# A change to a kernel

A Trainium2 kernel in raw Bass. Each change is traced through the code before it is run; then its result is given, and at the end why.

## The inputs

From the reference program:

~~~python
kernel_name = 'mk_adj_preln_d2_adj_r2_79a6ce'
~~~

The reference program's inputs, by name, type and shape:

~~~text
x: float32 [4096, 128]
adj: float32 [4096, 4096]
L0_gnn_W0: float32 [128, 128]
L0_gnn_b0: float32 [128]
L0_gnn_W1: float32 [128, 128]
L0_gnn_b1: float32 [128]
L1_gnn_W: float32 [128, 128]
L1_gnn_b: float32 [128]
~~~

## The kernel

This version passes the check below. Parts that the changes do not touch are left out, as marked.

~~~python
from contextlib import ExitStack
import concourse.bass as bass
from concourse import mybir
ALU = mybir.AluOpType
ACT = mybir.ActivationFunctionType
AX_X = mybir.AxisListType.X
F32 = mybir.dt.float32
F32R = mybir.dt.float32r
U8 = mybir.dt.uint8
U16 = mybir.dt.uint16
I32 = mybir.dt.int32
P = 128
EPS_LN = 1e-5
TINY = 2.0 ** -100
SAFE_SCORE = 60.0
def build(nc, x, adj, W0, b0, W1, b1, Wg, bg, out):
    N, E = x.shape
    assert E == P
    BW = 512
    NB = N // BW
    NJ = N // P
    RT = BW // P
    UNITS = NJ // 2
    CC = 1024
    NC = N // CC
    LOADS = NJ * NC
    CHUNKS, NATS, LEAD = 3, 2, 6
    SCALE = float(E) ** -0.5
    SLOTS = 4
    W = E + 1
# ... lines 31 to 34 left out
    hiT_dram = nc.dram_tensor("hiT_scratch", [P, N], F32, kind="Internal").ap()
    loT_dram = nc.dram_tensor("loT_scratch", [P, N], F32, kind="Internal").ap()
    x1_dram = nc.dram_tensor("x1_scratch", [P, NJ, P], F32, kind="Internal").ap()
    with ExitStack() as ctx:
        base = -(-nc.sbuf_base // 32) * 32
        at = {"next": base}
        SIZE = {F32: 4, F32R: 4, U8: 1, U16: 2, I32: 4}
# ... lines 42 to 66 left out
        minus_half, _, _ = place("minus_half", [P, NJ], F32)
# ... lines 68 to 102 left out
        x_in, _, _ = place("x_in", [P, NJ, P], F32, offset=adjT_at + 7 * blk)
        h_in, _, _ = place("h_in", [P, NJ, P], F32, offset=adjT_at + 6 * blk)
# ... lines 105 to 110 left out
        x_mv, _, o = place("x_mv", [P, NJ, 2], F32, offset=o)
        x_var, _, o = place("x_var", [P, NJ], F32, offset=o)
        x_rstd, _, o = place("x_rstd", [P, NJ], F32, offset=o)
# ... lines 114 to 120 left out
        def bank(name, shape):
            return ctx.enter_context(nc.psum_tensor(name, shape, F32))
        pS = bank("pS", [P, 2, 2, BW])
        pAcc = bank("pAcc", [P, 2, BW])
        pTurn = bank("pTurn", [P, BW])
        pMisc = bank("pMisc", [P, BW])
        def sem(name):
            return ctx.enter_context(nc.semaphore(name))
        def each(name, count):
            return [sem(f"{name}{k}") for k in range(count)]
        x_loaded, w_loaded, bias_loaded, col0_loaded = each("x_loaded", NJ // RT), sem("w_loaded"), sem("bias_loaded"), sem("col0_loaded")
        zeroed, consts_ready, node_ready = sem("zeroed"), sem("consts_ready"), sem("node_ready")
        x_stats_made, x_means_made, x_var_ready = sem("x_stats_made"), sem("x_means_made"), sem("x_var_ready")
        x_rstd_ready, h_ready = sem("x_rstd_ready"), sem("h_ready")
        w_turned, w_high_ready, w_low_ready = sem("w_turned"), sem("w_high_ready"), sem("w_low_ready")
        h_turned, high_ready, low_ready = sem("h_turned"), sem("high_ready"), sem("low_ready")
        col0_step, col0_counted, col0_total, nf_ready, rows_ready = (sem("col0_step"), sem("col0_counted"), sem("col0_total"),
                                                                     sem("nf_ready"), sem("rows_ready"))
        feat_made, feat_ready, feat_totalled = each("feat_made", 2), each("feat_ready", 2), each("feat_totalled", 2)
# ... lines 140 to 143 left out
        acc_kept, epi_step = each("acc_kept", 2), each("epi_step", 2)
        h1_turned, h1_high, h1_low, h1_stored = sem("h1_turned"), sem("h1_high"), sem("h1_low"), sem("h1_stored")
# ... lines 146 to 156 left out
        wide_by_dve, wide_by_act, adj_used = sem("wide_by_dve"), sem("wide_by_act"), sem("adj_used")
        agg_kept, res_made, res_ready, res_stored = sem("agg_kept"), sem("res_made"), sem("res_ready"), each("res_stored", 2)
        GROUPS = NJ // RT
        EPI = (7, 5)
        KEEP, PROJECT, FINISH = 11, 16, 22
        PROJECT_FIRST, FINISH_FIRST = 4, 9
        def wait(eng, s, value):
            if value > 0:
                eng.wait_ge(s, value)
        def load_of(k):
            b, c, tt = k // UNITS, k % UNITS // RT, k % RT
            return b, c, tt
        def group_bank(grp):
            return pS[:, (grp // 2) % 2, grp % 2, :]
        def feat_bank(L, grp):
            return pMisc[:, :] if L == 0 else (pMisc[:, :], pTurn[:, :], pMisc[:, :], pAcc[:, 0, :])[grp] if grp < 4 else pAcc[:, 1 - grp % 2, :]
        def adj_unit(b, u):
            return adjT[:, b, u, :].bitcast(U8).rearrange("p (i a) -> p a i", a=2)
        def adj_tile(b, t):
            return adj_unit(b, t // 2)[:, t % 2, :]
        def casts_before(g):
            return min(4 + g + min(g, LEAD - 4), LOADS)
        LATE = NJ - RT
        AGG = [(b, t) for b in range(2) for t in range(LATE)] + [(b, t) for b in range(2) for t in range(LATE, NJ)]
        AGG += [(b, t) for b in range(2, NB) for t in range(NJ)]
        AGG_AT = {bt: k for k, bt in enumerate(AGG)}
        def wide_on_act(k):
            return k % 3 != 2 if k < LATE else k % 2 == 1
        def wide_before(k):
            by_act = sum(wide_on_act(kk) for kk in range(k))
            return by_act, k - by_act
        def split_at(u):
            return u // 2 - 1 if u % 2 == 1 and u >= 3 else None
        def agg_bank(b):
            return pS[:, 0, b % 2, :]
        def project_bank(b, t):
            return pTurn if b == NB - 1 and t >= RT // 2 else pMisc
        def agg_done(b):
            return AGG_AT[b, NJ - 1] + 1
        def second_attention(eng, plain, guarded):
            eng.wait_ge(range_known, 1)
            safe = eng.value_load(all_safe[0:1, 0:1], min_val=0, max_val=1)
            with eng.If(safe == 1):
                plain()
            with eng.Else():
                guarded()
            eng.end_ifs()
# ... lines 204 to 207 left out
            def load_adj(k):
                b, c, tt = load_of(k)
                t = RT * b + tt
                wait(sp, cast_done, k - CHUNKS + 1)
                sp.dma_start(chunk[:, k % CHUNKS, :], adj_rows[t // 2, t % 2, :, c * CC:(c + 1) * CC])\
                    .then_inc(chunk_loaded[k % CHUNKS], 16)
            def turn_adj(k):
                b, c, tt = load_of(k)
                sp.wait_ge(cast_done, k + 1)
                if k == 5 * UNITS:
                    sp.wait_ge(rows_ready, 1)
                    sp.wait_ge(feat_ready[0], GROUPS)
                sp.dma_start_transpose(adjT[:, b, RT * c:RT * (c + 1), tt * P:(tt + 1) * P], nat[:, k % NATS, :].bitcast(U16))\
                    .then_inc(mask_landed[tt], 16)
            def store_h1(b):
                cols = slice(b * BW, (b + 1) * BW)
                sp.wait_ge(h1_high, b + 1)
                sp.dma_start(hiT_dram[:, cols], highT[:, :].bitcast(F32)).then_inc(h1_stored, 16)
                sp.wait_ge(h1_low, b + 1)
                sp.dma_start(loT_dram[:, cols], lowT[:, :].bitcast(F32)).then_inc(h1_stored, 16)
            def load_rows(grp):
                sp.dma_start(x_in[:, RT * grp:RT * (grp + 1), :].rearrange("p (m a) d -> p m (a d)", a=2),
                             x_rows[:, RT // 2 * grp:RT // 2 * (grp + 1), :]).then_inc(x_loaded[grp], 16)
# ... lines 231 to 254 left out
            def load_x(b):
                if b == 0:
                    sp.wait_ge(feat_ready[1], GROUPS)
                    sp.wait_ge(cast_done, LOADS)
                wait(sp, x1_stored, 16 * b)
                wait(sp, z_ready, b)
                sp.dma_start(x_block[:, :, :].rearrange("p (m a) d -> p m (a d)", a=2), x_rows[:, 2 * b:2 * b + 2, :])\
                    .then_inc(x_block_loaded, 16)
            def store_x1(b):
                sp.wait_ge(x1_made, b + 1)
                sp.dma_start(x1_dram[:, RT * b:RT * (b + 1), :], x_block[:, :, :]).then_inc(x1_stored, 16)
# ... lines 266 to 285 left out
        def _(pool):
            nc.gpsimd.memset(ident[:, :], 0.0).then_inc(zeroed, 1)
            nc.gpsimd.memset(ones[:, :], 1.0).then_inc(consts_ready, 1)
            pool.wait_ge(zeroed, 1)
            nc.gpsimd.affine_select(out=ident[:, :], in_=ident[:, :], compare_op=ALU.not_equal, fill=1.0, base=0,
                                    pattern=[[-1, P]], channel_multiplier=1).then_inc(consts_ready, 1)
            nc.gpsimd.iota(node[:, :], pattern=[[2 * P, UNITS], [1, 2]], base=0, channel_multiplier=2).then_inc(node_ready, 1)
            pool.dma_start(col0[:, :], adj[:, 0:1].rearrange("(p t) a -> p (t a)", p=P)).then_inc(col0_loaded, 16)
            nc.gpsimd.memset(minus_half[:, :], -0.5).then_inc(consts_ready, 1)
            nc.gpsimd.memset(feat[:, :, E:W], 1.0).then_inc(feat_ones, 1)
            nc.gpsimd.memset(tiny_row[:, E:W], N * TINY).then_inc(consts_ready, 1)
            pool.wait_ge(feat_ones, 1)
            pool.wait_ge(consts_ready, 4)
            def x_normal(grp):
                tiles = slice(RT * grp, RT * (grp + 1))
                pool.wait_ge(x_var_ready, grp + 1)
                nc.gpsimd.tensor_tensor(x_rstd[:, tiles], x_var[:, tiles], minus_half[:, tiles], ALU.pow).then_inc(x_rstd_ready, 1)
                pool.wait_ge(x_rstd_ready, grp + 1)
                for t in range(RT * grp, RT * (grp + 1)):
                    last = nc.gpsimd.tensor_scalar(h_in[:, t, :], x_in[:, t, :], x_mv[:, t, 0:1], x_rstd[:, t:t + 1],
                                                   ALU.subtract, ALU.mult)
                last.then_inc(h_ready, 1)
            def add_total(L, grp):
                wait(pool, feat_totalled[L], grp - 1)
                before = feat[:, 0:RT, 0:E] if grp == 1 else feat_total[:, :, :]
                nc.gpsimd.tensor_tensor(feat_total[:, :, :], before, feat[:, RT * grp:RT * (grp + 1), 0:E], ALU.add)\
                    .then_inc(feat_totalled[L], 1)
            def root_x1(b):
                pool.wait_ge(x1_var, b + 1)
                wait(pool, shift_ready, b)
                nc.gpsimd.tensor_tensor(rstd[:, :], var_eps[:, :], minus_half[:, 0:RT], ALU.pow).then_inc(x1_rstd, 1)
            def plain():
                for b in range(NB - 1):
                    root_x1(b)
            def guarded():
                for b in range(NB):
                    pool.wait_ge(row_max_step, (b + 1) * UNITS * 2)
                    nc.gpsimd.partition_all_reduce(max_all, row_max, P, bass.bass_isa.ReduceOp.max).then_inc(max_spread, 1)
                    if b < NB - 1:
                        root_x1(b)
            for grp in range(4):
                x_normal(grp)
            for grp in range(1, GROUPS):
                pool.wait_ge(feat_ready[0], grp + 1)
                add_total(0, grp)
                if grp + 3 < GROUPS:
                    x_normal(grp + 3)
            pool.wait_ge(deg_ready, 1)
            nc.gpsimd.tensor_tensor(dinv[:, :], deg[:, :], minus_half[:, :], ALU.pow).then_inc(dinv_ready, 1)
            pool.wait_ge(feat_ready[1], GROUPS)
            pool.wait_ge(epi_step[0], NB * EPI[0])
            for grp in range(1, GROUPS):
                add_total(1, grp)
            second_attention(pool, plain, guarded)
            root_x1(NB - 1)
            pool.wait_ge(x1_loaded, 16)
            pool.wait_ge(bg_loaded, 16)
            for b in range(NB):
                rows = x1[:, RT * b:RT * (b + 1), :]
# ... lines 345 to 347 left out
        def _(act):
            for k, w in enumerate((W0, W1, Wg)):
                act.dma_start(w_in[:, k, :], w).then_inc(w_loaded, 16)
            def cast_adj(k):
                b, c, tt = load_of(k)
                t = RT * b + tt
                act.wait_ge(chunk_loaded[k % CHUNKS], 16 * (k // CHUNKS + 1))
                if k >= NATS:
                    act.wait_ge(mask_landed[(k - NATS) % RT], 16 * ((k - NATS) // RT + 1))
                nc.scalar.activation(nat[:, k % NATS, :], chunk[:, k % CHUNKS, :], ACT.Copy,
                                     accum_out=deg_part[:, t, c:c + 1]).then_inc(cast_done, 1)
            def high_of_x(grp):
                act.wait_ge(h_turned, grp + 1)
                nc.scalar.activation(high[:, grp * BW:(grp + 1) * BW], pTurn[:, :], ACT.Relu).then_inc(high_ready, 1)
            act.wait_ge(w_turned, 3)
            nc.scalar.activation(W0T_high[:, :], pMisc[:, 0:P], ACT.Copy).then_inc(w_high_ready, 1)
            nc.scalar.activation(W1T_high[:, :], pMisc[:, P:2 * P], ACT.Copy).then_inc(w_high_ready, 1)
            nc.scalar.activation(WgT[:, :], pMisc[:, 2 * P:3 * P], ACT.Copy).then_inc(w_high_ready, 1)
            cast_adj(0)
            high_of_x(0)
            cast_adj(1)
            high_of_x(1)
            cast_adj(2)
            cast_adj(3)
            def keep_acc(L, b):
                act.wait_ge(prob_used[L], (b + 1) * UNITS)
                if L == 0:
                    wait(act, h1_stored, 32 * b)
                    wait(act, h1_low, b)
                else:
                    wait(act, x1_made, b)
                nc.scalar.activation(mixed[:, :, :].rearrange("p (k t) d -> p k (t d)", k=2), pAcc[:, :, 0:2 * W],
                                     ACT.Copy).then_inc(acc_kept[L], 1)
            def high_of_h1(b):
                act.wait_ge(h1_turned, b + 1)
                act.wait_ge(epi_step[0], b * EPI[0] + 6)
                if b == NB - 1:
                    act.wait_ge(scores_ready[0], NB * UNITS)
                dst = highT[:, :] if b < NB - 1 else high[:, b * BW:(b + 1) * BW]
                nc.scalar.activation(dst, pTurn[:, :], ACT.Copy).then_inc(h1_high, 1)
            def high_of_z(grp):
                act.wait_ge(z_ready, grp + 1)
                act.wait_ge(scores_ready[1], (NB - 1) * UNITS + min((RT // 2) * (grp + 1), UNITS))
                tiles = slice(RT * grp, RT * (grp + 1))
                nc.scalar.activation(z_high[:, tiles, :], z[:, tiles, :], ACT.Relu).then_inc(z_high_ready, 1)
            def attention(L):
                for b in range(NB):
                    for u in range(UNITS):
                        g = b * UNITS + u
                        if L == 1 and g < 2:
                            act.wait_ge(early_scores, g + 1)
                        else:
                            act.wait_ge(scores_ready[L], g + 1)
                        wait(act, prob_used[L], g - 1)
                        nc.scalar.activation(prob[:, u % 2, :, :], pS[:, u % 2, :, :], ACT.Exp,
                                             scale=SCALE).then_inc(exp_ready[L], 1)
                        if u == 0 and b > 0:
                            keep_acc(L, b - 1)
                        if L == 0 and b == 0 and u % 2 == 1 and u // 2 + 2 < GROUPS:
                            high_of_x(u // 2 + 2)
                        if L == 0:
                            for k in range(casts_before(g), casts_before(g + 1)):
                                cast_adj(k)
                        if L == 0 and b > 0 and u == 6:
                            high_of_h1(b - 1)
                        if L == 1 and b == NB - 1 and split_at(u) is not None:
                            high_of_z(split_at(u))
# ... lines 415 to 417 left out
            def guarded():
                for b in range(NB):
                    for u in range(UNITS):
                        act.wait_ge(shifted, b * UNITS + u + 1)
                        nc.scalar.activation(scan, scan, ACT.Exp, scale=SCALE).then_inc(exp_ready[1], 1)
                    if b < NB - 1:
                        keep_acc(1, b)
                for grp in range(GROUPS - 1):
                    high_of_z(grp)
# ... lines 427 to 435 left out
            def keep_agg(b, half=None):
                act.wait_ge(adj_used, agg_done(b))
                wait(act, res_made, b)
                cols = slice(0, BW) if half is None else slice(half * BW // 2, (half + 1) * BW // 2)
                nc.scalar.activation(aggT[:, cols], agg_bank(b)[:, cols], ACT.Copy).then_inc(agg_kept, 1)
# ... lines 441 to 457 left out
        def _(dve):
            def x_variances(grp):
                tiles = range(RT * grp, RT * (grp + 1))
                dve.wait_ge(x_loaded[grp], 16)
                for t in tiles:
                    last = nc.vector.bn_stats(x_stats[:, t, :], x_in[:, t, :])
                last.then_inc(x_stats_made, 1)
                dve.wait_ge(x_stats_made, grp + 1)
                for t in tiles:
                    last = nc.vector.bn_aggr(x_mv[:, t, :], x_stats[:, t, :])
                last.then_inc(x_means_made, 1)
                dve.wait_ge(x_means_made, grp + 1)
                sl = slice(tiles[0], tiles[-1] + 1)
                nc.vector.tensor_scalar(x_var[:, sl], x_mv[:, sl, 1], EPS_LN, None, ALU.add).then_inc(x_var_ready, 1)
            def low_of_x(grp):
                cols = slice(grp * BW, (grp + 1) * BW)
                dve.wait_ge(high_ready, grp + 1)
                nc.vector.scalar_tensor_tensor(out=low[:, cols], in0=pTurn[:, :], scalar=0.0,
                                               in1=high[:, cols].bitcast(F32), op0=ALU.max,
                                               op1=ALU.subtract).then_inc(low_ready, 1)
            def keep_feat(L, grp):
                dve.wait_ge(feat_made[L], grp + 1)
                row = bias0 if L == 0 else bias1
                nc.vector.tensor_tensor(feat[:, RT * grp:RT * (grp + 1), 0:E],
                                        feat_bank(L, grp).rearrange("p (t d) -> p t d", t=RT),
                                        row[:, :].rearrange("p (a d) -> p a d", a=1).broadcast_to([P, RT, P]),
                                        ALU.add).then_inc(feat_ready[L], 1)
            def count_rows(step):
                if step == 0:
                    dve.wait_ge(col0_loaded, 16)
# ... lines 488 to 492 left out
                else:
                    dve.wait_ge(col0_total, 1)
                    nc.vector.tensor_copy(nf_rows[:, :], pMisc[:, 3 * P:3 * P + 1]).then_inc(nf_ready, 1)
                    dve.wait_ge(nf_ready, 1)
                    dve.wait_ge(col0_step, 2)
                    nc.vector.tensor_scalar(attends[:, :], node_f[:, :], nf_rows[:, 0:1], None, ALU.is_ge).then_inc(col0_step, 1)
                    dve.wait_ge(col0_step, 3)
                    nc.vector.tensor_scalar(keeps[:, :], attends[:, :], -0.5, 1.0, ALU.mult, ALU.add).then_inc(rows_ready, 1)
            def prepare_at(u):
                if u % 2 == 0 and u // 2 + 3 < GROUPS:
                    x_variances(u // 2 + 3)
                if u % 2 == 1 and u // 2 + 2 < GROUPS:
                    low_of_x(u // 2 + 2)
                if u % 2 == 1 and u // 2 + 1 < GROUPS:
                    keep_feat(0, u // 2 + 1)
                if u == 12:
                    count_rows(0)
                if u == 14:
                    count_rows(1)
                if u == 15:
                    tiny(0)
            x_variances(0)
            x_variances(1)
            dve.wait_ge(w_high_ready, 3)
            nc.vector.tensor_tensor(W0T_low[:, :], pMisc[:, 0:P], W0T_high[:, :].bitcast(F32), ALU.subtract)\
                .then_inc(w_low_ready, 1)
            nc.vector.tensor_tensor(W1T_low[:, :], pMisc[:, P:2 * P], W1T_high[:, :].bitcast(F32), ALU.subtract)\
                .then_inc(w_low_ready, 1)
            low_of_x(0)
            x_variances(2)
            low_of_x(1)
            dve.wait_ge(bias_loaded, 32)
            dve.wait_ge(feat_ones, 1)
            dve.wait_ge(consts_ready, 4)
            keep_feat(0, 0)
            def tiny(L):
                dve.wait_ge(tiny_made[L], 1)
                nc.vector.tensor_scalar(tiny_row[:, 0:E], pMisc[:, 0:E], TINY, None, ALU.mult).then_inc(tiny_ready[L], 1)
            def epilogue(L, b, step):
                s = epi_step[L]
                done = b * EPI[L]
                tiles = slice(RT * b, RT * (b + 1))
                rows = mixed[:, :, 0:E]
                if step == 0:
                    dve.wait_ge(acc_kept[L], b + 1)
                    dve.wait_ge(tiny_ready[L], 1)
                    dve.wait_ge(rows_ready, 1)
                    nc.vector.tensor_tensor(mixed[:, :, :], mixed[:, :, :],
                                            tiny_row[:, :].rearrange("p (a d) -> p a d", a=1).broadcast_to([P, RT, W]),
                                            ALU.add).then_inc(s, 1)
                elif step == 1:
                    dve.wait_ge(s, done + 1)
                    nc.vector.reciprocal(rec[:, :], mixed[:, :, E]).then_inc(s, 1)
                elif step == 2:
                    dve.wait_ge(s, done + 2)
                    nc.vector.tensor_tensor(share[:, :], rec[:, :], attends[:, tiles], ALU.mult).then_inc(s, 1)
                elif step == 3:
                    dve.wait_ge(s, done + 3)
                    for t in range(RT):
                        last = nc.vector.scalar_tensor_tensor(out=mixed[:, t, 0:E], in0=mixed[:, t, 0:E],
                                                              scalar=share[:, t:t + 1], in1=feat[:, RT * b + t, 0:E],
                                                              op0=ALU.mult, op1=ALU.add)
                    last.then_inc(s, 1)
                elif step == 4:
                    dve.wait_ge(s, done + 4)
                    nc.vector.scalar_tensor_tensor(
                        out=rows, in0=rows, scalar=0.0,
                        in1=keeps[:, tiles].rearrange("p (t a) -> p t a", a=1).broadcast_to([P, RT, E]),
                        op0=ALU.max, op1=ALU.mult).then_inc(s, 1)
            def norms(b, step):
                if step == 0:
                    dve.wait_ge(epi_step[0], b * EPI[0] + 5)
                    wait(dve, h1_stored, 32 * b)
                    nc.vector.tensor_tensor(square[:, :, :], mixed[:, :, 0:E], mixed[:, :, 0:E], ALU.mult)\
                        .then_inc(epi_step[0], 1)
                else:
                    dve.wait_ge(epi_step[0], b * EPI[0] + 6)
                    nc.vector.tensor_reduce(norm[:, RT * b:RT * (b + 1)], square[:, :, :], AX_X, ALU.add)\
                        .then_inc(epi_step[0], 1)
            def low_of_h1(b):
                dve.wait_ge(h1_high, b + 1)
                cols = slice(b * BW, (b + 1) * BW)
                part_high, part_low = (highT[:, :], lowT[:, :]) if b < NB - 1 else (high[:, cols], low[:, cols])
                nc.vector.tensor_tensor(part_low, pTurn[:, :], part_high.bitcast(F32), ALU.subtract).then_inc(h1_low, 1)
            def residual(b):
                dve.wait_ge(epi_step[1], b * EPI[1] + 5)
                dve.wait_ge(x_block_loaded, 16 * (b + 1))
                nc.vector.tensor_tensor(x_block[:, :, :], x_block[:, :, :], mixed[:, :, 0:E], ALU.add).then_inc(x1_made, 1)
            def statistics(b):
                dve.wait_ge(x1_made, b + 1)
                for t in range(RT):
                    last = nc.vector.bn_stats(stats[:, t, :], x_block[:, t, :])
                last.then_inc(x1_stats, 1)
            def means(b):
                dve.wait_ge(x1_stats, b + 1)
                for t in range(RT):
                    last = nc.vector.bn_aggr(mean_var[:, t, :], stats[:, t, :])
                last.then_inc(x1_means, 1)
            def variances(b):
                dve.wait_ge(x1_means, b + 1)
                nc.vector.tensor_scalar(var_eps[:, :], mean_var[:, :, 1], EPS_LN, None, ALU.add).then_inc(x1_var, 1)
            def scales(b):
                dve.wait_ge(x1_rstd, b + 1)
                dve.wait_ge(dinv_ready, 1)
                nc.vector.tensor_tensor(row_scale[:, :], rstd[:, :], dinv[:, RT * b:RT * (b + 1)], ALU.mult)\
                    .then_inc(scale_ready, 1)
            def shifts(b):
                dve.wait_ge(scale_ready, b + 1)
                nc.vector.scalar_tensor_tensor(out=row_shift[:, :], in0=mean_var[:, :, 0], scalar=-1.0, in1=row_scale[:, :],
                                               op0=ALU.mult, op1=ALU.mult).then_inc(shift_ready, 1)
            def normal(b):
                dve.wait_ge(shift_ready, b + 1)
                for t in range(RT):
                    last = nc.vector.tensor_scalar(z[:, RT * b + t, :], x_block[:, t, :], row_scale[:, t:t + 1],
                                                   row_shift[:, t:t + 1], ALU.mult, ALU.add)
                last.then_inc(z_ready, 1)
            def add_self_loops(b):
                for t in range(RT):
                    diag = adj_tile(b, RT * b + t)[:, t * P:(t + 1) * P]
                    last = nc.vector.tensor_tensor(diag, diag, ident[:, :], ALU.add)
                last.then_inc(self_loops, 1)
# ... lines 614 to 626 left out
            def second_epilogue_at(b, u):
# ... lines 628 to 638 left out
                elif u == 5:
                    means(b)
                    variances(b)
                elif u == 10:
                    scales(b)
                    shifts(b)
                elif u == 11:
                    normal(b)
            def low_of_z(grp):
                dve.wait_ge(z_high_ready, grp + 1)
                tiles = slice(RT * grp, RT * (grp + 1))
                nc.vector.scalar_tensor_tensor(out=z_low[:, tiles, :], in0=z[:, tiles, :], scalar=0.0,
                                               in1=z_high[:, tiles, :].bitcast(F32), op0=ALU.max,
                                               op1=ALU.subtract).then_inc(z_low_ready, 1)
            def attention(L):
                for b in range(NB):
                    for u in range(UNITS):
                        g = b * UNITS + u
                        if L == 0 and u % RT == 0:
                            for tt in range(RT):
                                dve.wait_ge(mask_landed[tt], 16 * (g // RT + 1))
                        pr = prob[:, u % 2, :, :]
                        dve.wait_ge(exp_ready[L], g + 1)
                        nc.vector.tensor_tensor(pr, pr, adj_unit(b, u), ALU.mult).then_inc(prob_ready[L], 1)
                        if L == 0 and b == 0:
                            prepare_at(u)
                        if L == 1 and b == 0 and u == 10:
                            tiny(L)
                        if b > 0:
                            (first_epilogue_at if L == 0 else second_epilogue_at)(b - 1, u)
                        if L == 1 and b == NB - 1 and split_at(u) is not None:
                            low_of_z(split_at(u))
            attention(0)
            dve.wait_ge(prob_used[0], NB * UNITS)
            last = NB - 1
            for step in range(4):
                epilogue(0, last, step)
            keep_feat(1, 0)
            epilogue(0, last, 4)
            norms(last, 0)
            norms(last, 1)
            keep_feat(1, 1)
            dve.wait_ge(epi_step[0], NB * EPI[0])
            nc.vector.tensor_reduce(largest[:, :], norm[:, :], AX_X, ALU.max).then_inc(norm_top, 1)
            keep_feat(1, 2)
            low_of_h1(last)
            for grp in range(3, 6):
                keep_feat(1, grp)
            dve.wait_ge(norm_turned, 1)
            nc.vector.tensor_reduce(top[:, :], pMisc[0:1, P:2 * P], AX_X, ALU.max).then_inc(norm_row, 1)
            dve.wait_ge(norm_row, 1)
            nc.vector.tensor_scalar(all_safe[:, :], top[:, :], SAFE_SCORE / SCALE, None, ALU.is_le).then_inc(range_known, 1)
            keep_feat(1, 6)
            keep_feat(1, 7)
            dve.wait_ge(cast_done, LOADS)
            nc.vector.tensor_reduce(deg[:, :], deg_part[:, :, :], AX_X, ALU.add).then_inc(deg_summed, 1)
            dve.wait_ge(deg_summed, 1)
            nc.vector.tensor_scalar(deg[:, :], deg[:, :], 1.0, None, ALU.add).then_inc(deg_ready, 1)
            def guarded():
                tiny(1)
                for b in range(NB):
                    for u in range(UNITS):
                        g = b * UNITS + u
                        dve.wait_ge(scan_scores, g + 1)
                        if u == 0:
                            wait(dve, prob_used[1], b * UNITS)
                        wait(dve, row_max_step, 2 * g)
                        nc.vector.tensor_tensor(scan, pS[:, u % 2, :, :], adj_unit(b, u), ALU.mult).then_inc(masked, 1)
                        dve.wait_ge(masked, g + 1)
                        if u == 0:
                            wait(dve, max_spread, b)
                            nc.vector.tensor_copy(row_max, scan[:, 0, :]).then_inc(row_max_step, 1)
                        else:
                            nc.vector.tensor_tensor(row_max, row_max, scan[:, 0, :], ALU.max).then_inc(row_max_step, 1)
                        dve.wait_ge(row_max_step, 2 * g + 1)
                        nc.vector.tensor_tensor(row_max, row_max, scan[:, 1, :], ALU.max).then_inc(row_max_step, 1)
                    dve.wait_ge(max_spread, b + 1)
                    for u in range(UNITS):
                        g = b * UNITS + u
                        dve.wait_ge(scores_ready[1], g + 1)
                        wait(dve, prob_used[1], g)
                        for h in range(2):
                            last = nc.vector.tensor_tensor(scan[:, h, :], pS[:, u % 2, h, :], max_all, ALU.subtract)
                        last.then_inc(shifted, 1)
                        dve.wait_ge(exp_ready[1], g + 1)
                        nc.vector.scalar_tensor_tensor(out=scan, in0=scan, scalar=3e38, in1=adj_unit(b, u),
                                                       op0=ALU.min, op1=ALU.mult).then_inc(prob_ready[1], 1)
                    if b < NB - 1:
                        for u in range(UNITS):
                            second_epilogue_at(b, u)
                for grp in range(GROUPS - 1):
                    low_of_z(grp)
# ... lines 731 to 782 left out
        def _(pe):
            def product3(dst, a_high, a_low, b_high, b_low):
                nc.tensor.matmul(dst, a_high, b_high, start=True, stop=False)
                nc.tensor.matmul(dst, a_high, b_low, start=False, stop=False)
                return nc.tensor.matmul(dst, a_low, b_high, start=False, stop=True)
            def turn_h(grp):
                pe.wait_ge(h_ready, grp + 1)
                wait(pe, low_ready, grp)
                for t in range(4):
                    mm = nc.tensor.transpose(pTurn[:, t * P:(t + 1) * P], h_in[:, 4 * grp + t, :], ident[:, :])
                mm.then_inc(h_turned, 1)
            def make_feat(L, grp):
                if L == 0:
                    pe.wait_ge(low_ready, grp + 1)
                elif grp < NB - 1:
                    pe.wait_ge(h1_loaded[grp], 32)
                else:
                    pe.wait_ge(h1_low, NB)
                if L == 0:
                    wait(pe, feat_ready[0], grp - 0)
                else:
                    if grp == 3:
                        pe.wait_ge(acc_kept[0], NB)
                    wait(pe, feat_ready[1], grp - 1)
                WT_high, WT_low = (W0T_high, W0T_low) if L == 0 else (W1T_high, W1T_low)
                for t in range(4):
                    cols = slice((RT * grp + t) * P, (RT * grp + t + 1) * P)
                    mm = product3(feat_bank(L, grp)[:, t * P:(t + 1) * P], high[:, cols], low[:, cols],
                                  WT_high[:, :], WT_low[:, :])
                mm.then_inc(feat_made[L], 1)
            def sum_feat(L):
                pe.wait_ge(feat_totalled[L], GROUPS - 1)
                if L == 0:
                    pe.wait_ge(nf_ready, 1)
                for t in range(RT):
                    mm = nc.tensor.matmul(pMisc[:, 0:E], ones[:, :], feat_total[:, t, :], start=(t == 0), stop=(t == RT - 1))
                mm.then_inc(tiny_made[L], 1)
            pe.wait_ge(consts_ready, 4)
            pe.wait_ge(w_loaded, 48)
            for k in range(3):
                nc.tensor.transpose(pMisc[:, k * P:(k + 1) * P], w_in[:, k, :], ident[:, :]).then_inc(w_turned, 1)
            turn_h(0)
            turn_h(1)
            def unit_scores(b, u):
                rows = slice(b * BW, (b + 1) * BW)
                for h in range(2):
                    cols = slice((2 * u + h) * P, (2 * u + h + 1) * P)
                    mm = product3(pS[:, u % 2, h, :], high[:, cols], low[:, cols], high[:, rows], low[:, rows])
                return mm
            def first_scores(g):
                pe.wait_ge(h1_loaded[0], 32)
                unit_scores(0, g).then_inc(early_scores, 1)
            def scores(L, g):
                wait(pe, exp_ready[L], g - 1)
                if L == 0 and g < UNITS and g % 2 == 0:
                    pe.wait_ge(low_ready, g // 2 + 1)
                unit_scores(g // UNITS, g % UNITS).then_inc(scores_ready[L], 3 if L == 1 and g == 2 else 1)
            def mix(L, b, u, buf):
                pe.wait_ge(prob_ready[L], b * UNITS + u + 1)
                if u == 0:
                    wait(pe, acc_kept[L], b)
                if L == 0 and b == 0 and u % 2 == 0:
                    pe.wait_ge(feat_ready[0], u // 2 + 1)
                for h in range(2):
                    first, last = u == 0 and h == 0, u == UNITS - 1 and h == 1
                    for t in range(RT):
                        mm = nc.tensor.matmul(pAcc[:, t // 2, (t % 2) * W:(t % 2 + 1) * W],
                                              prob[:, buf, h, t * P:(t + 1) * P], feat[:, 2 * u + h, :],
                                              start=(first and t % 2 == 0), stop=(last and t % 2 == 1),
                                              skip_group_check=True)
                mm.then_inc(prob_used[L], 1)
            def turn_h1(b):
                pe.wait_ge(epi_step[0], b * EPI[0] + 5)
                wait(pe, h1_low, b)
                if b == NB - 1:
                    pe.wait_ge(feat_ready[1], 2)
                for t in range(RT):
                    mm = nc.tensor.transpose(pTurn[:, t * P:(t + 1) * P], mixed[:, t, 0:E], ident[:, :])
                mm.then_inc(h1_turned, 1)
            def prepare_at(u):
                if u % 2 == 0 and u // 2 + 2 < GROUPS:
                    turn_h(u // 2 + 2)
                if u % 2 == 1 and u // 2 + 1 < GROUPS:
                    make_feat(0, u // 2 + 1)
                if u == 14:
                    pe.wait_ge(col0_counted, 1)
                    pe.wait_ge(feat_ready[0], GROUPS)
                    nc.tensor.matmul(pMisc[:, 3 * P:3 * P + 1], ones[:, :], col0_sum[:, :], start=True, stop=True)\
                        .then_inc(col0_total, 1)
                if u == 15:
                    sum_feat(0)
            def attention(L):
                if L == 0:
                    scores(L, 0)
                if L == 0:
                    pe.wait_ge(w_low_ready, 2)
                    make_feat(0, 0)
                for b in range(NB):
                    for u in range(UNITS):
                        g = b * UNITS + u
                        if g + 1 < NB * UNITS and (L == 0 or g > 0):
                            scores(L, g + 1)
                        if L == 0 and b == 0:
                            prepare_at(u)
                        if L == 1 and b == 0 and u == 8:
                            sum_feat(L)
                        if L == 0 and b > 0 and u == 5:
                            turn_h1(b - 1)
                        mix(L, b, u, u % 2)
            def guarded():
                sum_feat(1)
                for b in range(NB):
                    for u in range(UNITS):
                        g = b * UNITS + u
                        if u < 2:
                            wait(pe, shifted, b * UNITS)
                        else:
                            pe.wait_ge(masked, g - 1)
                        unit_scores(b, u).then_inc(scan_scores, 1)
                    pe.wait_ge(max_spread, b + 1)
                    for u in range(UNITS):
                        if u >= 2:
                            pe.wait_ge(shifted, b * UNITS + u - 1)
                        unit_scores(b, u).then_inc(scores_ready[1], 1)
                        mix(1, b, u, 0)
            attention(0)
            make_feat(1, 0)
            make_feat(1, 1)
            pe.wait_ge(exp_ready[0], NB * UNITS)
            first_scores(0)
            make_feat(1, 2)
            make_feat(1, 3)
            turn_h1(NB - 1)
            make_feat(1, 4)
            make_feat(1, 5)
            first_scores(1)
            pe.wait_ge(norm_top, 1)
            pe.wait_ge(feat_ready[1], 3)
            nc.tensor.transpose(pMisc[0:1, P:2 * P], largest[:, :], ident[:, :]).then_inc(norm_turned, 1)
            make_feat(1, 6)
            make_feat(1, 7)
            pe.wait_ge(feat_ready[1], GROUPS)
            second_attention(pe, lambda: attention(1), guarded)
            def project(b, tiles=range(RT)):
                pe.wait_ge(agg_kept, b + 1 + (b == NB - 1 and tiles[0] > 0))
                wait(pe, res_ready, b)
                for t in tiles:
                    mm = nc.tensor.matmul(project_bank(b, t)[:, t * P:(t + 1) * P], aggT[:, t * P:(t + 1) * P], WgT[:, :],
                                          start=True, stop=True)
                mm.then_inc(res_made, 1)
            pe.wait_ge(exp_ready[1], NB * UNITS)
            for k, (b, t) in enumerate(AGG):
# ... lines 935 to 941 left out
                if t == 0:
                    wait(pe, agg_kept, b - 1)
                nc.tensor.matmul(agg_bank(b), z_high[:, t, :], adj_wide[:, k % SLOTS, :], start=(t == 0), stop=False)
                nc.tensor.matmul(agg_bank(b), z_low[:, t, :], adj_wide[:, k % SLOTS, :], start=False,
# ... lines 946 to 952 left out
_INS = ['x', 'adj', 'L0_gnn_W0', 'L0_gnn_b0', 'L0_gnn_W1', 'L0_gnn_b1', 'L1_gnn_W', 'L1_gnn_b']
_OUTS = [((4096, 128), 'float32')]
def kernel(**inputs):
# ... lines 956 to 961 left out
    for name in _INS:
        a = _np.ascontiguousarray(inputs[name])
        arrays[f"in_{name}_dram"] = a
        args.append(nc.dram_tensor(f"in_{name}_dram", a.shape, _mybir.dt.from_np(a.dtype), kind="ExternalInput").ap())
    for i, (shape, dtype) in enumerate(_OUTS):
        dt = _mybir.dt.from_np(_np.dtype(dtype))
        args.append(nc.dram_tensor(f"out_{i}_dram", shape, dt, kind="ExternalOutput").ap())
# ... lines 969 to 972 left out
~~~

## The check

Each version is built for the chip and then run in the instruction-level simulator with its race detector on. The run must end, and the outputs must be finite and agree with the reference within bounds. A version can fail by a data race, a semaphore race, a deadlock, NaN or inf, wrong values, a read of memory that it has not written, or a refusal by the build. The simulator fills memory that was never written with NaN and refuses most reads of bytes that still belong to an earlier tile.

## Change 1, to the kernel above

~~~diff
--- before.py
+++ after.py
@@ -131,7 +131,7 @@
         x_loaded, w_loaded, bias_loaded, col0_loaded = each("x_loaded", NJ // RT), sem("w_loaded"), sem("bias_loaded"), sem("col0_loaded")
         zeroed, consts_ready, node_ready = sem("zeroed"), sem("consts_ready"), sem("node_ready")
         x_stats_made, x_means_made, x_var_ready = sem("x_stats_made"), sem("x_means_made"), sem("x_var_ready")
-        x_rstd_ready, h_ready = sem("x_rstd_ready"), sem("h_ready")
+        x_rstd_ready, h_ready, h_ready_late = sem("x_rstd_ready"), sem("h_ready"), sem("h_ready_late")
         w_turned, w_high_ready, w_low_ready = sem("w_turned"), sem("w_high_ready"), sem("w_low_ready")
         h_turned, high_ready, low_ready = sem("h_turned"), sem("high_ready"), sem("low_ready")
         col0_step, col0_counted, col0_total, nf_ready, rows_ready = (sem("col0_step"), sem("col0_counted"), sem("col0_total"),
@@ -157,6 +157,8 @@
         wide_by_dve, wide_by_act, adj_used = sem("wide_by_dve"), sem("wide_by_act"), sem("adj_used")
         agg_kept, res_made, res_ready, res_stored = sem("agg_kept"), sem("res_made"), sem("res_ready"), each("res_stored", 2)
         GROUPS = NJ // RT
+        EARLY = 2
+        AHEAD = 4
         EPI = (7, 5)
         KEEP, PROJECT, FINISH = 11, 16, 22
         PROJECT_FIRST, FINISH_FIRST = 4, 9
@@ -169,7 +171,7 @@
         def group_bank(grp):
             return pS[:, (grp // 2) % 2, grp % 2, :]
         def feat_bank(L, grp):
-            return pMisc[:, :] if L == 0 else (pMisc[:, :], pTurn[:, :], pMisc[:, :], pAcc[:, 0, :])[grp] if grp < 4 else pAcc[:, 1 - grp % 2, :]
+            return pMisc[:, :] if L == 0 else (pMisc[:, :], pTurn[:, :], pAcc[:, 0, :], pAcc[:, 1, :])[grp] if grp < 4 else (pMisc, pTurn)[grp % 2][:, :]
         def adj_unit(b, u):
             return adjT[:, b, u, :].bitcast(U8).rearrange("p (i a) -> p a i", a=2)
         def adj_tile(b, t):
@@ -297,14 +299,15 @@
             pool.wait_ge(feat_ones, 1)
             pool.wait_ge(consts_ready, 4)
             def x_normal(grp):
-                tiles = slice(RT * grp, RT * (grp + 1))
-                pool.wait_ge(x_var_ready, grp + 1)
-                nc.gpsimd.tensor_tensor(x_rstd[:, tiles], x_var[:, tiles], minus_half[:, tiles], ALU.pow).then_inc(x_rstd_ready, 1)
                 pool.wait_ge(x_rstd_ready, grp + 1)
                 for t in range(RT * grp, RT * (grp + 1)):
                     last = nc.gpsimd.tensor_scalar(h_in[:, t, :], x_in[:, t, :], x_mv[:, t, 0:1], x_rstd[:, t:t + 1],
                                                    ALU.subtract, ALU.mult)
-                last.then_inc(h_ready, 1)
+                last.then_inc(h_ready_late, 1)
+            def x_root(grp):
+                tiles = slice(RT * grp, RT * (grp + 1))
+                pool.wait_ge(x_var_ready, grp + 1)
+                nc.gpsimd.tensor_tensor(x_rstd[:, tiles], x_var[:, tiles], minus_half[:, tiles], ALU.pow).then_inc(x_rstd_ready, 1)
             def add_total(L, grp):
                 wait(pool, feat_totalled[L], grp - 1)
                 before = feat[:, 0:RT, 0:E] if grp == 1 else feat_total[:, :, :]
@@ -315,27 +318,33 @@
                 wait(pool, shift_ready, b)
                 nc.gpsimd.tensor_tensor(rstd[:, :], var_eps[:, :], minus_half[:, 0:RT], ALU.pow).then_inc(x1_rstd, 1)
             def plain():
+                totals()
                 for b in range(NB - 1):
                     root_x1(b)
+            def totals():
+                pool.wait_ge(epi_step[0], NB * EPI[0])
+                for grp in range(1, GROUPS):
+                    pool.wait_ge(feat_ready[1], grp + 1)
+                    add_total(1, grp)
             def guarded():
+                totals()
                 for b in range(NB):
                     pool.wait_ge(row_max_step, (b + 1) * UNITS * 2)
                     nc.gpsimd.partition_all_reduce(max_all, row_max, P, bass.bass_isa.ReduceOp.max).then_inc(max_spread, 1)
                     if b < NB - 1:
                         root_x1(b)
             for grp in range(4):
-                x_normal(grp)
+                x_root(grp)
+                if grp >= EARLY:
+                    x_normal(grp)
             for grp in range(1, GROUPS):
                 pool.wait_ge(feat_ready[0], grp + 1)
                 add_total(0, grp)
                 if grp + 3 < GROUPS:
+                    x_root(grp + 3)
                     x_normal(grp + 3)
             pool.wait_ge(deg_ready, 1)
             nc.gpsimd.tensor_tensor(dinv[:, :], deg[:, :], minus_half[:, :], ALU.pow).then_inc(dinv_ready, 1)
-            pool.wait_ge(feat_ready[1], GROUPS)
-            pool.wait_ge(epi_step[0], NB * EPI[0])
-            for grp in range(1, GROUPS):
-                add_total(1, grp)
             second_attention(pool, plain, guarded)
             root_x1(NB - 1)
             pool.wait_ge(x1_loaded, 16)
@@ -359,11 +368,11 @@
             def high_of_x(grp):
                 act.wait_ge(h_turned, grp + 1)
                 nc.scalar.activation(high[:, grp * BW:(grp + 1) * BW], pTurn[:, :], ACT.Relu).then_inc(high_ready, 1)
+            cast_adj(0)
             act.wait_ge(w_turned, 3)
             nc.scalar.activation(W0T_high[:, :], pMisc[:, 0:P], ACT.Copy).then_inc(w_high_ready, 1)
             nc.scalar.activation(W1T_high[:, :], pMisc[:, P:2 * P], ACT.Copy).then_inc(w_high_ready, 1)
             nc.scalar.activation(WgT[:, :], pMisc[:, 2 * P:3 * P], ACT.Copy).then_inc(w_high_ready, 1)
-            cast_adj(0)
             high_of_x(0)
             cast_adj(1)
             high_of_x(1)
@@ -469,6 +478,12 @@
                 dve.wait_ge(x_means_made, grp + 1)
                 sl = slice(tiles[0], tiles[-1] + 1)
                 nc.vector.tensor_scalar(x_var[:, sl], x_mv[:, sl, 1], EPS_LN, None, ALU.add).then_inc(x_var_ready, 1)
+            def x_normal(grp):
+                dve.wait_ge(x_rstd_ready, grp + 1)
+                for t in range(RT * grp, RT * (grp + 1)):
+                    last = nc.vector.tensor_scalar(h_in[:, t, :], x_in[:, t, :], x_mv[:, t, 0:1], x_rstd[:, t:t + 1],
+                                                   ALU.subtract, ALU.mult)
+                last.then_inc(h_ready, 1)
             def low_of_x(grp):
                 cols = slice(grp * BW, (grp + 1) * BW)
                 dve.wait_ge(high_ready, grp + 1)
@@ -512,14 +527,17 @@
                 if u == 15:
                     tiny(0)
             x_variances(0)
-            x_variances(1)
+            x_normal(0)
             dve.wait_ge(w_high_ready, 3)
             nc.vector.tensor_tensor(W0T_low[:, :], pMisc[:, 0:P], W0T_high[:, :].bitcast(F32), ALU.subtract)\
                 .then_inc(w_low_ready, 1)
+            x_variances(1)
+            x_normal(1)
+            low_of_x(0)
+            x_variances(2)
+            dve.wait_ge(w_high_ready, 3)
             nc.vector.tensor_tensor(W1T_low[:, :], pMisc[:, P:2 * P], W1T_high[:, :].bitcast(F32), ALU.subtract)\
                 .then_inc(w_low_ready, 1)
-            low_of_x(0)
-            x_variances(2)
             low_of_x(1)
             dve.wait_ge(bias_loaded, 32)
             dve.wait_ge(feat_ones, 1)
@@ -639,10 +657,10 @@
                 elif u == 5:
                     means(b)
                     variances(b)
-                elif u == 10:
+                elif u == 7:
                     scales(b)
                     shifts(b)
-                elif u == 11:
+                elif u == 8:
                     normal(b)
             def low_of_z(grp):
                 dve.wait_ge(z_high_ready, grp + 1)
@@ -662,7 +680,9 @@
                         nc.vector.tensor_tensor(pr, pr, adj_unit(b, u), ALU.mult).then_inc(prob_ready[L], 1)
                         if L == 0 and b == 0:
                             prepare_at(u)
-                        if L == 1 and b == 0 and u == 10:
+                        if L == 1 and b == 0 and u % 2 == 1 and u // 2 + AHEAD < GROUPS:
+                            keep_feat(1, u // 2 + AHEAD)
+                        if L == 1 and b == 0 and u == 14:
                             tiny(L)
                         if b > 0:
                             (first_epilogue_at if L == 0 else second_epilogue_at)(b - 1, u)
@@ -671,30 +691,28 @@
             attention(0)
             dve.wait_ge(prob_used[0], NB * UNITS)
             last = NB - 1
-            for step in range(4):
+            for step in range(5):
                 epilogue(0, last, step)
+            norms(last, 0)
             keep_feat(1, 0)
-            epilogue(0, last, 4)
-            norms(last, 0)
             norms(last, 1)
             keep_feat(1, 1)
             dve.wait_ge(epi_step[0], NB * EPI[0])
             nc.vector.tensor_reduce(largest[:, :], norm[:, :], AX_X, ALU.max).then_inc(norm_top, 1)
-            keep_feat(1, 2)
             low_of_h1(last)
-            for grp in range(3, 6):
-                keep_feat(1, grp)
             dve.wait_ge(norm_turned, 1)
             nc.vector.tensor_reduce(top[:, :], pMisc[0:1, P:2 * P], AX_X, ALU.max).then_inc(norm_row, 1)
             dve.wait_ge(norm_row, 1)
             nc.vector.tensor_scalar(all_safe[:, :], top[:, :], SAFE_SCORE / SCALE, None, ALU.is_le).then_inc(range_known, 1)
-            keep_feat(1, 6)
-            keep_feat(1, 7)
+            for grp in range(2, AHEAD):
+                keep_feat(1, grp)
             dve.wait_ge(cast_done, LOADS)
             nc.vector.tensor_reduce(deg[:, :], deg_part[:, :, :], AX_X, ALU.add).then_inc(deg_summed, 1)
             dve.wait_ge(deg_summed, 1)
             nc.vector.tensor_scalar(deg[:, :], deg[:, :], 1.0, None, ALU.add).then_inc(deg_ready, 1)
             def guarded():
+                for grp in range(AHEAD, GROUPS):
+                    keep_feat(1, grp)
                 tiny(1)
                 for b in range(NB):
                     for u in range(UNITS):
@@ -786,7 +804,10 @@
                 nc.tensor.matmul(dst, a_high, b_low, start=False, stop=False)
                 return nc.tensor.matmul(dst, a_low, b_high, start=False, stop=True)
             def turn_h(grp):
-                pe.wait_ge(h_ready, grp + 1)
+                if grp < EARLY:
+                    pe.wait_ge(h_ready, grp + 1)
+                else:
+                    pe.wait_ge(h_ready_late, grp - EARLY + 1)
                 wait(pe, low_ready, grp)
                 for t in range(4):
                     mm = nc.tensor.transpose(pTurn[:, t * P:(t + 1) * P], h_in[:, 4 * grp + t, :], ident[:, :])
@@ -801,9 +822,12 @@
                 if L == 0:
                     wait(pe, feat_ready[0], grp - 0)
                 else:
-                    if grp == 3:
+                    if grp == 2:
                         pe.wait_ge(acc_kept[0], NB)
-                    wait(pe, feat_ready[1], grp - 1)
+                    if grp >= 4:
+                        pe.wait_ge(range_known, 1)
+                        pe.wait_ge(feat_ready[1], grp - 1)
+                        pe.wait_ge(h1_low, NB)
                 WT_high, WT_low = (W0T_high, W0T_low) if L == 0 else (W1T_high, W1T_low)
                 for t in range(4):
                     cols = slice((RT * grp + t) * P, (RT * grp + t + 1) * P)
@@ -841,8 +865,8 @@
                 pe.wait_ge(prob_ready[L], b * UNITS + u + 1)
                 if u == 0:
                     wait(pe, acc_kept[L], b)
-                if L == 0 and b == 0 and u % 2 == 0:
-                    pe.wait_ge(feat_ready[0], u // 2 + 1)
+                if b == 0 and u % 2 == 0:
+                    pe.wait_ge(feat_ready[L], u // 2 + 1)
                 for h in range(2):
                     first, last = u == 0 and h == 0, u == UNITS - 1 and h == 1
                     for t in range(RT):
@@ -884,12 +908,16 @@
                             scores(L, g + 1)
                         if L == 0 and b == 0:
                             prepare_at(u)
-                        if L == 1 and b == 0 and u == 8:
+                        if L == 1 and b == 0 and u % 2 == 1 and u // 2 + AHEAD < GROUPS:
+                            make_feat(1, u // 2 + AHEAD)
+                        if L == 1 and b == 0 and u == 13:
                             sum_feat(L)
                         if L == 0 and b > 0 and u == 5:
                             turn_h1(b - 1)
                         mix(L, b, u, u % 2)
             def guarded():
+                for grp in range(AHEAD, GROUPS):
+                    make_feat(1, grp)
                 sum_feat(1)
                 for b in range(NB):
                     for u in range(UNITS):
@@ -907,21 +935,16 @@
                         mix(1, b, u, 0)
             attention(0)
             make_feat(1, 0)
-            make_feat(1, 1)
             pe.wait_ge(exp_ready[0], NB * UNITS)
             first_scores(0)
-            make_feat(1, 2)
-            make_feat(1, 3)
+            make_feat(1, 1)
             turn_h1(NB - 1)
-            make_feat(1, 4)
-            make_feat(1, 5)
             first_scores(1)
             pe.wait_ge(norm_top, 1)
-            pe.wait_ge(feat_ready[1], 3)
+            pe.wait_ge(feat_ready[1], 1)
             nc.tensor.transpose(pMisc[0:1, P:2 * P], largest[:, :], ident[:, :]).then_inc(norm_turned, 1)
-            make_feat(1, 6)
-            make_feat(1, 7)
-            pe.wait_ge(feat_ready[1], GROUPS)
+            for grp in range(2, AHEAD):
+                make_feat(1, grp)
             second_attention(pe, lambda: attention(1), guarded)
             def project(b, tiles=range(RT)):
                 pe.wait_ge(agg_kept, b + 1 + (b == NB - 1 and tiles[0] > 0))
~~~

### Trace

1. Hunks in order.
- New semaphore `h_ready_late`; constants `EARLY = 2`, `AHEAD = 4`.
- `feat_bank(1, grp)` becomes pMisc, pTurn, pAcc0, pAcc1, pMisc, pTurn, pMisc, pTurn.
- Pool: `x_root` splits from `x_normal`; Pool normalises groups 2 to 7; the layer-1 totals move into both branches.
- ACT: `cast_adj(0)` comes before the weight copies.
- DVE: `x_normal` for groups 0 and 1; W1T_low moves later; scales/shifts go from u 10 to 7, normal from 11 to 8.
- DVE attention(1): keep_feat 4 to 7 at odd u, `tiny` at u 14. The tail is reordered; guarded gains four keep_feat.
- PE: `turn_h` waits split; `make_feat` waits change; `mix` waits on `feat_ready[L]`; make_feat 4 to 7 move into attention(1) or guarded; sum_feat in attention(1) goes from u 8 to 13; the tail is reordered.

2. Constants: N=4096, so NB=8, NJ=32, RT=4, UNITS=16, GROUPS=8.

3. Can the start-up lock? DVE runs x_variances(0) (x_var_ready 1), then x_normal(0) waits `x_rstd_ready` 1. Pool's x_root(0) needs only x_var_ready 1 plus constants that DVE does not make. Pool skips x_normal for 0 and goes to x_root(1), which needs x_var_ready 2. DVE reaches x_variances(1) after `w_high_ready` 3. That needs ACT's `cast_adj(0)`, which needs chunk 0 from SP; load_adj(0) itself has no wait. SP's issue order is in lines left out, and no printed line ties it to the weight copies. Then x_normal(1) gives h_ready 2, low_of_x(0) gives low_ready 1, and turn_h(1) proceeds. Pool's x_root(2) needs x_var_ready 3, which DVE gives after low_of_x(0). No cycle.

4. Are the h counts right? h_ready reaches 2, from DVE only. turn_h(2) waits h_ready_late 1, turn_h(3) waits 2, turn_h(7) waits 6; Pool increments for groups 2 to 7, six times. Each semaphore has one incrementing engine. x_rstd_ready is raised by Pool alone, once per group, and read by both.

5. Is the DVE x_normal legal and ordered? All operands are F32 in SBUF, with one tensor input and two F32 [P,1] scalars, so the shared scalar dtype rule holds. x_mv was followed by a wait on `x_means_made`; x_rstd is covered by the Pool semaphore. h_in for groups 0 and 1 is written by DVE alone.

6. W1T_low reads pMisc[P:2P] later. The next PE write to pMisc is make_feat(0,0), behind `pe.wait_ge(w_low_ready, 2)`. ACT's reads of pMisc ended at w_high_ready 3. Meanwhile turn_h uses pTurn, another bank. Closed.

7. The tail of layer 0. DVE waits prob_used[0] 128 and runs epilogue steps 0 to 4 (epi_step 54), norms(7,0) (55), keep_feat(1,0), norms(7,1) (56), keep_feat(1,1), largest. PE: make_feat(1,0) to pMisc, first_scores(0), make_feat(1,1) to pTurn. turn_h1(7) waits epi_step 54, h1_low 7 and feat_ready[1] 2. The second keep_feat needs feat_made 2, issued before turn_h1, so it is met. ACT's high_of_h1(7) waits epi_step 55; met.

8. Does make_feat(1,1) overwrite pTurn before low_of_h1(6) read it? Its place within first_epilogue_at is left out. Any placement at a u below 15 in block 7 is ordered by the later prob_ready waits in mix, and the relevant sequence is not altered. No printed line opens a race there.

9. norm transposition into pMisc: `feat_ready[1]` at least 1 means the read of group 0 is over (2 was already waited). DVE reads `top`, and range_known follows. make_feat(1,2) goes to pAcc0 behind `acc_kept[0], NB`, and (1,3) to pAcc1 behind the same wait. Both banks had their last layer-0 read in that copy. Neither needs a feat_ready wait, since the banks are separate.

10. Can mix(1,0,0) clear pAcc while keep_feat(1,2) or (1,3) reads it? mix waits `prob_ready[1]` 1. The increment sits on a DVE multiply issued after keep_feat(1,3). The Trainium skill calls DVE strict FIFO, so two SBUF/PSUM reads issued earlier are past before that multiply completes. In guarded, prob_ready comes later still. The suspicion has no path left.

11. Moved features, banks:
- make_feat(1,4), pMisc, at u=1: range_known 1 closes the `top` read.
- (1,5), pTurn, u=3: `h1_low` 8 closes low_of_h1(7), which itself followed h1_high 8.
- (1,6), pMisc, u=5: feat_ready 5 means keep_feat 4 has read.
- (1,7), pTurn, u=7: feat_ready 6 means keep_feat 5 has read.

12. Moved features, deadlock. At u=1, PE does scores(2) (exp_ready 1), make_feat 4, mix(1). DVE at u=1 multiplies, then keep_feat(1,4) waits feat_made 5. make_feat(1,4) needs feat_ready 3, already 4 from the prologue. PE's mix(0) before it needed only prob_ready 1. At u=5, make_feat 6 needs feat_ready 5, given by DVE at u=1. At u=7, 6 was given at u=3. Progress each trip.

13. Does mix read features in time? Unit u reads tiles 2u and 2u+1, group u//2. At u=0 the wait is 1, at u=8 it is 5, at u=14 it is 8. Odd units share the group. DVE reaches 8 at u=7. Writes go to groups 4 to 7 while PE reads 0 to 3; disjoint.

14. The removed `feat_ready[1], GROUPS` wait and early make_feats also covered `high`/`low` columns for scores. scores(8) is issued at u=7 and reads group 4, whose h1_loaded was waited at u=1. Group 5 is first read by scores(10) at u=9, waited at u=3; group 6 by scores(12), waited at u=5; group 7 by scores(14), behind h1_low 8. Groups 2 and 3 were waited before the branch. Covered.

15. Totals and sum. Pool waits epi_step 56, then feat_ready[1] 2 to 8, with add_total counts 1 to 7. sum_feat at u=13 waits feat_totalled 7, which implies feat_ready 8, so the pMisc read of group 6 is over. scores(14) was issued before it, so DVE can pass u=13 and 14; tiny at u=14 waits tiny_made, which is on its way. The first layer-1 epilogue starts in block 1. feat_total's old reader, sum_feat(0), lies behind the epi_step chain through tiny_ready[0]. SP's load_x only starts later, when feat_ready[1] is 8.

16. Guarded: PE makes 4 to 7, DVE keeps them, Pool totals, then sum_feat, then tiny. make_feat(1,6) waits 5, which DVE gives. No cycle.

17. scales at u=7 need x1_rstd, from Pool's root_x1 after variances at u=5, and Pool has finished totals. The order means, scales, normal is kept. second_epilogue_at is partly left out; an earlier branch on 7 or 8 cannot be seen.

18. Weighing: no fault found. The riskiest new access is mix(1,0,0) writing pAcc just after features were read from it; `pe.wait_ge(prob_ready[L], b * UNITS + u + 1)` closes it through DVE order. Next is scores reading late h1 groups, closed by the waits in make_feat. The forecast is a pass.

Verdict before the run: it passes the check (chance of passing: 85 in 100).

### Result

The version passed the check. It also gave the right result on a Trainium2 chip.

## Why change 1 passed

A near version failed with a data race:

~~~text
PsumBankConflict: PSUM bank conflict (core 0): DVE READ(pMisc) and the earlier Activation READ(pMisc) both use PSUM bank 7, partitions 0-31, and nothing orders them: the earlier instruction is Activation instruction #7 and engine DVE is only synchronized with Activation instructions through #5.
Prior Instruction I-974 : ACT Activation out=[dt.float32@WgT_57_set:[[128, 128], [1, 128]]] in=[dt.float32@pMisc_set+256:[[512, 128], [1, 128]], 0, 1, 0] func=ActivationFunctionType.Copy  update:S[w_high_ready]++1
[cut]
~~~

From that version to this one:

~~~diff
--- before.py
+++ after.py
@@ -529,5 +529,5 @@
             x_variances(0)
             x_normal(0)
-            dve.wait_ge(w_high_ready, 1)
+            dve.wait_ge(w_high_ready, 3)
             nc.vector.tensor_tensor(W0T_low[:, :], pMisc[:, 0:P], W0T_high[:, :].bitcast(F32), ALU.subtract)\
                 .then_inc(w_low_ready, 1)
~~~

The easiest place to break is the start-up read of pMisc. `cast_adj(0)` now runs first on ACT, and three ACT copies then read pMisc into `W0T_high`, `W1T_high` and `WgT`, each raising `w_high_ready` by 1. DVE's `W0T_low` subtraction reads the same bank. Its data needs only the first copy, but `dve.wait_ge(w_high_ready, 3)` holds it until all three ACT reads have completed.

The near version waited for 1. The message names DVE READ(pMisc) against Activation #7, whose output is `WgT`, with DVE synchronized only through #5. Columns `0:P` and `2 * P:3 * P` are disjoint, yet both lie in bank 7. The rule comes from the message and agrees with the Trainium skill on PSUM, under which ScalarE and VectorE reads of one bank and quadrant collide even at disjoint columns. The near version was not run on the chip.

The later `W1T_low` read lies behind the same count. PE cannot refill pMisc for layer 0 until `pe.wait_ge(w_low_ready, 2)`. In layer 1, make_feat(1,0) refills the bank first, after layer 0's last mix, whose `prob_ready[0]` wait lies behind the DVE read in tiny(0). After it the norm transpose is held by `feat_ready[1]`, make_feat(1,4) by `range_known`, make_feat(1,6) by `feat_ready[1]` and sum_feat(1) by `feat_totalled[1]`.

The trace in hindsight. The forecast was right. Step 6 decided the start-up risk: ACT's pMisc reads end at `w_high_ready` 3. It asked this for `W1T_low` and never named the wait before `W0T_low`, which the change leaves at 3, as the thing separating two reads. Step 12 is false in "needed only prob_ready 1": mix(1, 0, 0) also waits `feat_ready[1]` 1, since `b == 0 and u % 2 == 0`; that count is already 4, so progress stands. Steps 3, 8 and 17 rested partly on left-out lines: SP's load order, first_epilogue_at and second_epilogue_at. The pass settles these doubts for the branch that the test's inputs take; which branch that is, is not printed.

To carry over. When a wait on another engine's PSUM reads is moved or lowered, count every read that engine still has to make in the same bank and quadrant, not only the one whose result is needed: two reads at disjoint columns still collide.
